# A change to a kernel

A Trainium2 kernel in raw Bass. Each change is traced through the code before it is run; then its result is given, and at the end why.

## The inputs

From the reference program:

~~~python
kernel_name = 'mk_prb_d1_jaxref_r8_989fe9'
_drawn_inputs = setup_inputs
def setup_inputs(seed: int=0):
    np.random.seed(seed)
    _w = jnp.asarray
    def _L0_attn_setup():
        import jax, jax.numpy as jnp
        import numpy as np
        H = 16
        TOPK_RATIO = 0.05
        LN_EPS = 1e-05
        def _layernorm(t, gamma, beta):
            mu = t.mean(-1, keepdims=True)
            var = t.var(-1, keepdims=True)
            return (t - mu) * jax.lax.rsqrt(var + LN_EPS) * gamma + beta
        key = jax.random.key(seed)
        ks = jax.random.split(key, 4)
        B, N, C = (2, 256, 128)
        x = jax.random.normal(ks[0], (B, N, C), dtype=jnp.float32)
        Wqkv = jax.random.normal(ks[1], (3 * C, C), dtype=jnp.float32) * (1.0 / np.sqrt(C))
        Wproj = jax.random.normal(ks[2], (C, C), dtype=jnp.float32) * (1.0 / np.sqrt(C))
        return {'x': x, 'Wqkv': Wqkv, 'bqkv': jnp.zeros((3 * C,), jnp.float32), 'q_gamma': jnp.ones((C // H,), jnp.float32), 'q_beta': jnp.zeros((C // H,), jnp.float32), 'k_gamma': jnp.ones((C // H,), jnp.float32), 'k_beta': jnp.zeros((C // H,), jnp.float32), 'alpha': jnp.full((H,), 0.5, jnp.float32), 'Wproj': Wproj, 'bproj': jnp.zeros((C,), jnp.float32)}
    _L0_attn_in = _L0_attn_setup()
    def _L0_ffn_setup():
        import jax, jax.numpy as jnp
        import numpy as np
        NUM_OPS, B, T, D = (8, 8, 64, 128)
        key = jax.random.key(seed)
        k1, k2, k3, k4 = jax.random.split(key, 4)
        x = jax.random.normal(k1, (B, T, D), dtype=jnp.float32)
        W = jax.random.normal(k2, (NUM_OPS, D, D), dtype=jnp.float32) * 0.02
        b = jnp.zeros((NUM_OPS, D), dtype=jnp.float32)
        logits = 0.001 * jax.random.normal(k3, (NUM_OPS,), dtype=jnp.float32)
        u = jax.random.uniform(k4, (NUM_OPS,), dtype=jnp.float32, minval=1e-06, maxval=1.0 - 1e-06)
        return {'x': x, 'W': W, 'b': b, 'logits': logits, 'u': u}
    _L0_ffn_in = _L0_ffn_setup()
    _d = {'L0_attn_x': _L0_attn_in['x'], 'L0_attn_Wqkv': _L0_attn_in['Wqkv'], 'L0_attn_bqkv': _L0_attn_in['bqkv'], 'L0_attn_q_gamma': _L0_attn_in['q_gamma'], 'L0_attn_q_beta': _L0_attn_in['q_beta'], 'L0_attn_k_gamma': _L0_attn_in['k_gamma'], 'L0_attn_k_beta': _L0_attn_in['k_beta'], 'L0_attn_alpha': _L0_attn_in['alpha'], 'L0_attn_Wproj': _L0_attn_in['Wproj'], 'L0_attn_bproj': _L0_attn_in['bproj'], 'L0_ffn_W': _L0_ffn_in['W'], 'L0_ffn_b': _L0_ffn_in['b'], 'L0_ffn_logits': _L0_ffn_in['logits'], 'L0_ffn_u': _L0_ffn_in['u']}
    _x0 = _d['L0_attn_x']
    _d['L0_attn_x'] = jax.random.normal(jax.random.fold_in(jax.random.key(seed), 1), (32, 256, 128), dtype=_x0.dtype)
    del _x0
    return _d
def setup_inputs(seed=0):
    import zlib
    import numpy as np
    out = dict(_drawn_inputs(seed))
    spreads = {'L0_attn_bqkv': (0.0, 0.1),
     'L0_attn_q_gamma': (1.0, 0.2),
     'L0_attn_q_beta': (0.0, 0.1),
     'L0_attn_k_gamma': (1.0, 0.2),
     'L0_attn_k_beta': (0.0, 0.8),
     'L0_attn_alpha': (0.5, 0.6),
     'L0_attn_bproj': (0.0, 0.1),
     'L0_ffn_b': (0.0, 0.1)}
    factors = {}
    for name, (base, spread) in spreads.items():
        noise = np.random.default_rng([zlib.crc32(name.encode()), seed]).standard_normal(out[name].shape)
        drawn = base * np.exp(spread * noise) if base else spread * noise
        out[name] = jnp.asarray(drawn.astype(out[name].dtype))
    for name, factor in factors.items():
        out[name] = (out[name] * factor).astype(out[name].dtype)
    return out
~~~

## The kernel

This version passes the check below. Parts that the changes do not touch are left out, as marked.

~~~python
from contextlib import ExitStack
import numpy as np
import concourse.bass as bass
from concourse import mybir
F32 = mybir.dt.float32
BF16 = mybir.dt.bfloat16
ALU = mybir.AluOpType
ACT = mybir.ActivationFunctionType
AX_X = mybir.AxisListType.X
P = 128
H = 16
D = 8
C = H * D
N = 256
NT = N // P
TOPK = max(1, int(N * 0.05))
LN_EPS = 1e-5
SUM_EPS = 1e-8
SHARE_MIN = 1e-20
Z_EPS = 1e-6
SIDE_SCALE = float(np.float32(D) ** -0.25)
UNITS = H // 2
TILES = 4
QUADS = H // 4
VW = 32
VA = D + 1
REMOVED = -1.0
HUGE = float(2 ** 40)
PARTS = 3
SLOTS = [(0, 0), (0, 1), (0, 2), (1, 0), (1, 1), (1, 2), (2, 0), (2, 1)]
SLOTS_OF = ((slice(0, 3), slice(3, 6), slice(6, 8)), (slice(0, 8, 3), slice(1, 8, 3), slice(2, 8, 3)))
ROWS = len(SLOTS) * D
POOL_TILES = (3, 2, 4, 3, 4, 3, 3, 2)
POOL_SUM = sum(POOL_TILES)
POOL_UPTO = tuple(sum(POOL_TILES[:v]) for v in range(UNITS + 1))
RING = 8
FIRST = 4
XRING = 4
STEPS = 5
GROUPS = 2 * NT * H
def wait(engine, semaphore, value):
    if isinstance(value, int) and value <= 0:
        return None
    return engine.wait_ge(semaphore, value)
def wait_alone(engine, semaphore, value, passed):
    w = wait(engine, semaphore, value)
    if w is not None:
        w.then_inc(passed, 1)
def build(nc, x, Wqkv, bqkv, q_gamma, q_beta, k_gamma, k_beta, alpha, Wproj, bproj, W, bW, logits, u, y):
    B = x.shape[0]
    OPS = W.shape[0]
    assert x.shape[1:] == (N, C) and 2 * ROWS == P
    for side in range(2):
        for p in range(PARTS):
            assert [parts[side] for parts in SLOTS[SLOTS_OF[side][p]]] == [p] * sum(parts[side] == p for parts in SLOTS)
    scratch = nc.dram_tensor("part_slots", (2, H * ROWS, N), BF16, kind="Internal").ap()
    x_t = x.rearrange("b (t p) c -> b p t c", p=P)
    y_t = y.rearrange("b (t p) c -> b p t c", p=P)
    def exists(batch):
        return not isinstance(batch, int) or 0 <= batch < B
    with ExitStack() as ctx:
        def sb(name, shape, dt=F32):
            return ctx.enter_context(nc.sbuf_tensor(name, shape, dt))
        def ps(name, shape, dt=F32):
            return ctx.enter_context(nc.psum_tensor(name, shape, dt))
        def sem(name):
            return ctx.enter_context(nc.semaphore(name))
        ident = sb("ident", [P, P])
        minus_huge = sb("minus_huge", [P, P], BF16)
        minus_one = sb("minus_one", [P, P], BF16)
        gather = sb("gather", [P, P])
        eps_ident = sb("eps_ident", [P, P])
        own_head = sb("own_head", [P, H, VA])
        ones_row = sb("ones_row", [1, P])
        eps_row = sb("eps_row", [1, H, VA])
        w_in = sb("w_in", [P, 4, P])
        w_qk = sb("w_qk", [P, 2 * C])
        w_v = sb("w_v", [P, C])
        w_proj = sb("w_proj", [P, C])
        w_mean = sb("w_mean", [P, 2 * H])
# ... lines 81 to 98 left out
        x_sb = sb("x_sb", [P, 2, NT, C])
# ... lines 100 to 102 left out
        rsqrt = sb("rsqrt", [P, 4, GROUPS + NT])
        x_shift = sb("x_shift", [P, 2, NT])
        xn = sb("xn", [P, NT, C])
# ... lines 106 to 122 left out
        v_aug = sb("v_aug", [P, 2, NT, H, VW])
# ... lines 124 to 130 left out
        sums_rec, lin_rec, k_rec = (over_rec[:, i * NT * H:(i + 1) * NT * H] for i in range(3))
        lin = sb("lin", [P, 2, NT, C])
        x_res = sb("x_res", [P, NT, C])
        top = sb("top", [P, 2, TILES, 9])
        drop = sb("drop", [P, 2, TILES, 9])
        e8 = sb("e8", [P, 2, TILES, 8])
        next8 = sb("next8", [P, RING, TILES, 8])
        rest = sb("rest", [P, TILES, N])
        e = sb("e", [P, RING, TILES, N])
        below = sb("below", [P, RING, TILES, N], BF16)
        kept = sb("kept", [P, 4, 2, NT, N])
        z = sb("z", [P, 2, NT, H])
        oT = sb("oT", [P, 2, QUADS, N])
        o_sparse = sb("o_sparse", [P, NT, C])
        osT = sb("osT", [P, N])
        out_sb = sb("out_sb", [P, NT, C])
        score_ps = ps("score_ps", [P, 2, 2, NT, N])
        turn_ps = ps("turn_ps", [P, 2, NT, N])
        pv_ps = ps("pv_ps", [P, 512])
        work_ps = ps("work_ps", [P, 512])
        names = """wqk_loaded wvp_loaded bq_loaded gb_loaded gate_loaded ops_loaded even_x_loaded odd_x_loaded res_loaded y_stored
            pool_const pool_step gather_ready ident_ready setup_p setup_q gate_step
            wqk_copied w_vpT wvp_copied wqk_ready bqk_ready gb_ready gate_diff gate_logs mix_ready wv_ready bv_ready head_ready bout_ready
            scores_ready top_ready rest_ready next_ready drop_ready e8_ready waits_passed
            exp_done below_pool below_act turn_ready turn_copied pv_ready pv_copied
            x_stats x_mean rsqrt_step rsqrt_ready newton xn_ready
            w_xT xT_copied w_qk_ready sq_ready sq_step raw_ready ss_ready
            n_step qkn_ready w_qkT w_rest part_ready slots_written first_loaded slots_loaded
            dmax_ready dsub_ready dexp_ready ksum_step ksum_ready over_logs over_ready feat_ready
            w_v_ready v_copied w_kv kv_ready w_qfT qfT_copied w_lin lin_copied lin_ready
            w_turn sums_copied eps_ready osp_ready w_osT osT_copied w_out y_ready""".split()
        s = {n: sem(n) for n in names}
        x_loaded = (s["even_x_loaded"], s["odd_x_loaded"])
        block = ctx.enter_context(nc.Block())
        def iterations(engine, body):
            for it in range(-2, B + 2):
                body(it, it % 2, it % XRING)
        @block.sync
        def _(sp):
            sp.dma_start(x_sb[:, 0], x_t[0]).then_inc(x_loaded[0], 16)
            sp.dma_start(b_row[:, :], bqkv.partition_broadcast(PARTS)).then_inc(s["bq_loaded"], 16)
            sp.dma_start(mix[:, 0, :], alpha.partition_broadcast(P)).then_inc(s["gate_loaded"], 16)
# ... lines 173 to 175 left out
            sp.dma_start(w_in[:, 3, :], Wproj).then_inc(s["wvp_loaded"], 16)
            sp.dma_start(x_sb[:, 1], x_t[1]).then_inc(x_loaded[1], 16)
            for i, (g_in, b_in) in enumerate(((q_gamma, q_beta), (k_gamma, k_beta))):
                sp.dma_start(gamma_in[:, i, :], g_in.partition_broadcast(P)).then_inc(s["gb_loaded"], 16)
# ... lines 180 to 183 left out
            def store(it):
                if exists(it - 2):
                    wait_alone(sp, s["y_ready"], it - 1, s["waits_passed"])
                    sp.dma_start(y_t[it - 2], out_sb[:]).then_inc(s["y_stored"], 16)
            def body(it, par, xr):
# ... lines 189 to 195 left out
                if exists(it + 1):
# ... lines 197 to 208 left out
                    for units, loaded in ((slice(0, FIRST), "first_loaded"), (slice(FIRST, UNITS), "slots_loaded")):
                        for side, dst in enumerate((q_slots, k_slots)):
                            sp.dma_start(dst[:, nxt, units],
                                         scratch[side].rearrange("(g p) n -> p g n", p=P)[:, units]).then_inc(
                                             s[loaded], 16)
                store(it)
# ... lines 215 to 217 left out
        def _(pool):
            def select(out, op, fill, base_, pattern, mult, n):
                pool.wait_ge(s["pool_step"], n)
                return nc.gpsimd.affine_select(out=out, in_=out, compare_op=op, fill=fill, base=base_,
                                               pattern=pattern, channel_multiplier=mult)
            nc.gpsimd.memset(ident[:], 0.0).then_inc(s["pool_step"], 1)
            select(ident[:], ALU.not_equal, 1.0, 0, [[-1, P]], 1, 1).then_inc(s["ident_ready"], 1)
            nc.gpsimd.memset(minus_huge[:], 0.0).then_inc(s["pool_step"], 1)
            nc.gpsimd.memset(own_head[:], 1.0).then_inc(s["pool_step"], 1)
            nc.gpsimd.memset(ones_row[:], 1.0).then_inc(s["pool_const"], 1)
            nc.gpsimd.memset(ones3[:], 1.0).then_inc(s["gather_ready"], 1)
            nc.gpsimd.memset(v_aug[:], 0.0).then_inc(s["pool_step"], 1)
            select(minus_huge[:], ALU.not_equal, -HUGE, 0, [[-1, P]], 1, 4).then_inc(s["pool_const"], 1)
            select(own_head[:], ALU.is_ge, 0.0, 0, [[-D, H], [0, VA]], 1, 4).then_inc(s["pool_step"], 1)
            select(own_head[:], ALU.is_ge, 0.0, D - 1, [[D, H], [0, VA]], -1, 5).then_inc(s["pool_const"], 1)
            for par in range(2):
                nc.gpsimd.memset(v_aug[:, par, :, :, D:VA], 1.0).then_inc(s["pool_const"], 1)
            nc.gpsimd.memset(top[:], 0.0).then_inc(s["pool_const"], 1)
            nc.gpsimd.memset(eps_row[:], 0.0).then_inc(s["pool_step"], 1)
            pool.wait_ge(s["pool_step"], 6)
            nc.gpsimd.memset(eps_row[:, :, D:VA], Z_EPS).then_inc(s["pool_const"], 1)
            nc.gpsimd.memset(gather[:], 0.0).then_inc(s["pool_step"], 1)
            nc.gpsimd.memset(minus_one[:], 0.0).then_inc(s["pool_step"], 1)
            used = gather[:, 0:4 * VA].rearrange("p (j e) -> p j e", e=VA)
            spare = gather[:, 4 * VA:].rearrange("p (j e) -> p j e", e=VW - VA)
            select(used, ALU.not_equal, 1.0, 0, [[-VW, 4], [-1, VA]], 1, 7).then_inc(s["gather_ready"], 1)
            select(spare, ALU.not_equal, 1.0, -VA, [[-VW, 4], [-1, VW - VA]], 1, 7).then_inc(s["gather_ready"], 1)
            select(minus_one[:], ALU.not_equal, -1.0, 0, [[-1, P]], 1, 8).then_inc(s["gather_ready"], 1)
            pool.wait_ge(s["pool_const"], 7)
            gb = gamma[:].rearrange("p a h d -> p (a h d)")
            bb = beta[:].rearrange("p a h d -> p (a h d)")
            def halves(ap):
                return ap.rearrange("p (t f) -> p t f", t=NT)
            def heads(ap):
                return ap.rearrange("p (g d) -> p g d", d=D)
            def spread(ap):
                return ap.unsqueeze(2).to_broadcast([P, NT * 2 * H, D])
            def refine(it):
                lo = 0 if exists(it + 1) else GROUPS
                hi = GROUPS + NT if exists(it + 2) else GROUPS
                n = STEPS * (it + 2)
                v, r, half, out = (rsqrt[:, i, lo:hi] for i in range(4))
                pool.wait_ge(s["rsqrt_ready"], 2 * (it + 3))
                nc.gpsimd.tensor_tensor(half, half, v, ALU.mult).then_inc(s["newton"], 1)
                wait_alone(pool, s["newton"], n + 1, s["waits_passed"])
                nc.gpsimd.tensor_scalar(half, half, -1.0, 1.5, ALU.mult, ALU.add).then_inc(s["newton"], 1)
                pool.wait_ge(s["newton"], n + 2)
                nc.gpsimd.tensor_tensor(out, r, half, ALU.mult).then_inc(s["newton"], 1)
            def shift(it):
                n = STEPS * (it + 2)
                pool.wait_ge(s["newton"], n + 3)
                nc.gpsimd.tensor_tensor(x_shift[:, 0], moments[:, GROUPS:, 0], rsqrt[:, 3, GROUPS:],
                                        ALU.mult).then_inc(s["newton"], 1)
                wait_alone(pool, s["newton"], n + 4, s["waits_passed"])
                nc.gpsimd.tensor_scalar(x_shift[:, 1], x_shift[:, 0], -1.0, None, ALU.mult).then_inc(s["newton"], 1)
            def normalise(it, n):
                if n == 0:
                    pool.wait_ge(s["raw_ready"], it + 2)
                    pool.wait_ge(s["newton"], STEPS * (it + 2) + 3)
                    nc.gpsimd.tensor_tensor(heads(qk_a[:]), heads(qk_raw[:]), spread(rsqrt[:, 3, 0:GROUPS]),
                                            ALU.mult).then_inc(s["n_step"], 1)
                else:
                    pool.wait_ge(s["n_step"], 2 * (it + 1) + n)
                    dst, src, other, op, done = (
                        (qk_b, qk_a, gb, ALU.mult, "n_step"), (qkn, qk_b, bb, ALU.add, "qkn_ready"))[n - 1]
                    nc.gpsimd.tensor_tensor(halves(dst[:]), halves(src[:]),
                                            other.unsqueeze(1).to_broadcast([P, NT, 2 * C]),
                                            op).then_inc(s[done], 1)
            step = [0]
            def setup(ins):
                step[0] += 1
                ins.then_inc(s["setup_q"], 1)
                pool.wait_ge(s["setup_q"], step[0])
            def stage_shares():
# ... lines 292 to 316 left out
                nc.gpsimd.tensor_tensor(v4, v4, mix[:, 3, :].unsqueeze(2).to_broadcast([P, H, D]),
                                        ALU.mult).then_inc(s["wv_ready"], 1)
                nc.gpsimd.tensor_scalar(eps_ident[:], ident[:], SUM_EPS, None, ALU.mult).then_inc(s["eps_ready"], 1)
            def body(it, par, xr):
                nxt = 1 - par
                for u_ in range(UNITS):
# ... lines 323 to 325 left out
                    if exists(it):
                        q = u_ % 2
                        wait(pool, s["e8_ready"], g - 1)
                        wait_alone(pool, s["top_ready"], TILES * (g + 1), s["waits_passed"])
                        nc.gpsimd.tensor_tensor(drop[:, q], top[:, q], top[:, q, :, 1:2].to_broadcast(
                            [P, TILES, 9]), ALU.subtract).then_inc(s["drop_ready"], 1)
                    if u_ == 0 and it >= 0 and exists(it + 1):
                        pool.wait_ge(s["sq_ready"], it + 2)
                        src = qk_sq[:].rearrange("p (g d) -> p g d", d=D)
                        for i, (dst, w) in enumerate(((sq_half[:], 4), (sq_quarter[:], 2),
                                                      (moments[:, 0:GROUPS, 1:2], 1))):
                            if i:
                                pool.wait_ge(s["sq_step"], 2 * it + i)
                            nc.gpsimd.tensor_tensor(dst, src[:, :, 0:w], src[:, :, w:2 * w], ALU.add).then_inc(
                                s["sq_step" if i < 2 else "ss_ready"], 1)
                            src = dst
                    if u_ == 2 and it >= 0 and exists(it + 1):
                        normalise(it, 1)
                    if u_ == 3 and it >= 0 and exists(it + 1):
                        normalise(it, 2)
                    if exists(it if u_ >= 2 else it - 1):
                        r = (u_ - 2) % RING
                        for t in range(POOL_TILES[r]):
                            wait_alone(pool, s["next_ready"], TILES * (g - 2) + t + 1, s["waits_passed"])
                            nc.gpsimd.tensor_scalar(below[:, r, t, :], e[:, r, t, :],
                                                    next8[:, r, t, TOPK - 9:TOPK - 8], None,
                                                    ALU.is_lt).then_inc(s["below_pool"], 1)
                    if u_ == 1 and it >= 0 and (exists(it + 1) or exists(it + 2)):
                        refine(it)
                    if u_ == 1 and it >= 0 and exists(it + 1):
                        normalise(it, 0)
                    if u_ == 3 and it >= 0 and exists(it + 1):
                        pool.wait_ge(s["dmax_ready"], it + 2)
                        nc.gpsimd.tensor_tensor(heads(d_sub[:]), heads(qkn[:]), spread(d_max[:]),
                                                ALU.subtract).then_inc(s["dsub_ready"], 1)
                    if u_ == 4 and it >= -1 and exists(it + 2):
                        shift(it)
                    if u_ == 0 and exists(it - 1):
                        pool.wait_ge(s["over_ready"], it + 1)
                        nc.gpsimd.tensor_tensor(lin[:, nxt].rearrange("p t (h d) -> p (t h) d", d=D),
                                                lin_raw[:, :, 0:D],
                                                lin_rec.unsqueeze(2).to_broadcast([P, NT * H, D]),
                                                ALU.mult).then_inc(s["lin_ready"], 1)
                    if u_ == 5 and exists(it + 1):
                        pool.wait_ge(s["dexp_ready"], it + 2)
                        src = qk_exp[:, nxt, :, 1, :].rearrange("p t (h d) -> p t h d", d=D)
                        for i, (dst, w) in enumerate(((k_half[:], 4), (k_quarter[:], 2),
                                                      (k_sum.unsqueeze(2), 1))):
                            if i:
                                pool.wait_ge(s["ksum_step"], 2 * (it + 1) + i)
                            dst = dst.rearrange("p (t h) w -> p t h w", t=NT)
                            nc.gpsimd.tensor_tensor(dst, src[:, :, :, 0:w], src[:, :, :, w:2 * w], ALU.add).then_inc(
                                s["ksum_step" if i < 2 else "ksum_ready"], 1)
                            src = dst
                    if u_ == 7 and exists(it + 1):
                        pool.wait_ge(s["over_ready"], it + 2)
                        pool.wait_ge(s["dexp_ready"], it + 2)
                        nc.gpsimd.tensor_tensor(k_feat[:].rearrange("p t (h d) -> p t h d", d=D),
                                                qk_exp[:, nxt, :, 1, :].rearrange("p t (h d) -> p t h d", d=D),
                                                k_rec.rearrange("p (t h) -> p t h", t=NT).unsqueeze(3).to_broadcast(
                                                    [P, NT, H, D]), ALU.mult).then_inc(s["feat_ready"], 1)
                    if u_ == 7 and exists(it - 1):
                        pool.wait_ge(s["over_ready"], it + 2)
                        nc.gpsimd.tensor_tensor(o_sparse[:].rearrange("p t (h d) -> p (t h) d", d=D),
                                                sums_sb[:, :, 0:D],
# ... lines 391 to 396 left out
            def setup(ins):
                step[0] += 1
                ins.then_inc(s["setup_p"], 1)
                dve.wait_ge(s["setup_p"], step[0])
# ... lines 401 to 413 left out
            def newton(cols, n):
                v, r, half, out = (rsqrt[:, i, cols] for i in range(4))
                dve.wait_ge(s["rsqrt_ready"], 2 * (n // STEPS + 1))
                nc.vector.tensor_tensor(half, half, v, ALU.mult).then_inc(s["newton"], 1)
                alone(s["newton"], n + 1)
                nc.vector.tensor_scalar(half, half, -1.0, 1.5, ALU.mult, ALU.add).then_inc(s["newton"], 1)
                dve.wait_ge(s["newton"], n + 2)
                nc.vector.tensor_tensor(out, r, half, ALU.mult).then_inc(s["newton"], 1)
# ... lines 422 to 455 left out
            def stage_squares():
                dve.wait_ge(s["sq_ready"], 1)
                nc.vector.tensor_reduce(moments[:, 0:GROUPS, 1], qk_sq[:].rearrange("p (g d) -> p g d", d=D), AX_X, ALU.add).then_inc(
                    s["ss_ready"], 1)
            def stage_normalise():
                newton(slice(0, GROUPS + NT), STEPS)
                def heads(ap):
                    return ap.rearrange("p (g d) -> p g d", d=D)
                def halves(ap):
                    return ap.rearrange("p (t f) -> p t f", t=NT)
                def spread(ap):
                    return ap.unsqueeze(2).to_broadcast([P, NT * 2 * H, D])
# ... lines 468 to 495 left out
            def stage_select():
                dve.wait_ge(s["ops_loaded"], 16 * 3)
                for dst, src, n in ((w_sel, w_ops, P), (b_sel, b_ops, PARTS)):
                    setup(nc.vector.tensor_tensor(src[:], src[:], gate[0:n, 8, :].unsqueeze(2).to_broadcast([n, OPS, C]),
                                                  ALU.mult))
                    setup(nc.vector.tensor_tensor(src[:, 0:4], src[:, 0:4], src[:, 4:8], ALU.add))
                    setup(nc.vector.tensor_tensor(src[:, 0:2], src[:, 0:2], src[:, 2:4], ALU.add))
                    setup(nc.vector.tensor_tensor(dst[:], src[:, 0], src[:, 1], ALU.add))
            def stage_out_bias():
                setup(nc.vector.tensor_tensor(b_out[:], b_out[:], b_sel[:], ALU.add))
                in_parts(b_out[:], slice(3 * C, 4 * C)).then_inc(s["bout_ready"], 1)
            def alone(semaphore, value):
                wait_alone(dve, semaphore, value, s["waits_passed"])
            def body(it, par, xr):
                nxt = 1 - par
                def largest(g, q, t):
                    alone(s["scores_ready"], g + 1)
                    nc.vector.max(top[:, q, t, 1:9], score_ps[:, q, t // 2, t % 2, :]).then_inc(s["top_ready"], 1)
                def remove(u_, t):
                    g1 = it * UNITS + u_ - 1
                    wait(dve, s["next_ready"], TILES * (g1 - 1) + t + 1)
                    alone(s["e8_ready"], g1 + 1)
                    nc.vector.match_replace(rest[:, t, :], e8[:, (u_ - 1) % 2, t, :], e[:, (u_ - 1) % RING, t, :],
                                            REMOVED).then_inc(s["rest_ready"], 1)
                def following(u_, t):
                    alone(s["rest_ready"], TILES * (it * UNITS + u_ - 1) + t + 1)
                    nc.vector.max(next8[:, (u_ - 1) % RING, t, :], rest[:, t, :]).then_inc(s["next_ready"], 1)
# ... lines 523 to 584 left out
        def _(act):
# ... lines 586 to 591 left out
            def stage_gate():
                act.wait_ge(s["gate_diff"], 1)
                act.wait_ge(s["gate_loaded"], 16 * 3)
                nc.scalar.activation(gate[:, 9, :], gate[:, 3, :], ACT.Exp,
                                     accum_out=gate[:, 5, 0:1]).then_inc(s["gate_step"], 1)
                nc.scalar.activation(gate[:, 10, :], gate[:, 1, :], ACT.Ln).then_inc(s["gate_step"], 1)
                nc.scalar.activation(mix[:, 1, :], mix[:, 0, :], ACT.Exp, scale=-1.0).then_inc(s["gate_logs"], 1)
                act.wait_ge(s["gate_step"], 2)
                nc.scalar.activation(gate[:, 5, 1:2], gate[:, 5, 0:1], ACT.Ln)
                nc.scalar.activation(gate[:, 6, :], gate[:, 10, :], ACT.Ln, scale=-1.0).then_inc(s["gate_logs"], 1)
# ... lines 602 to 620 left out
            def over_range(it):
                first = 0 if exists(it - 1) else 1 if exists(it) else 2
                last = 3 if exists(it + 1) else 2 if exists(it) else 1
                return first * NT * H, last * NT * H
            def body(it, par, xr):
                nxt = 1 - par
                for u_ in range(UNITS):
# ... lines 628 to 645 left out
                    if u_ == 3 and exists(it):
                        act.wait_ge(s["w_lin"], it + 1)
                        wait(act, s["lin_ready"], it)
                        nc.scalar.copy(lin_raw.rearrange("p g e -> p (g e)"), work_ps[:, 0:NT * H * VA]).then_inc(
                            s["lin_copied"], 1)
                    if u_ == 4 and exists(it + 1):
                        act.wait_ge(s["w_qkT"], it + 2)
                        wait(act, s["slots_written"], 16 * 2 * PARTS * (it + 1))
                        nc.scalar.copy(part[:, 0], work_ps[:].rearrange("p (a n) -> p a n", a=2)).then_inc(
                            s["part_ready"], 1)
                    if u_ == 6 and exists(it + 1):
# ... lines 657 to 660 left out
                    if exists(it):
                        act.wait_ge(s["drop_ready"], g + 1)
                        if u_ == 0:
                            wait(act, s["w_turn"], it - 1)
                        wait(act, s["turn_ready"], g - RING + 1)
                        for t in range(TILES):
                            nc.scalar.activation(e[:, u_ % RING, t, :], score_ps[:, u_ % 2, t // 2, t % 2, :], ACT.Exp,
                                                 bias=drop[:, u_ % 2, t, 0:1],
                                                 accum_out=z[:, par, t % 2, 2 * u_ + t // 2:2 * u_ + t // 2 + 1]
                                                 ).then_inc(s["exp_done"], 1)
                        nc.scalar.activation(e8[:, u_ % 2], drop[:, u_ % 2, :, 1:9], ACT.Exp).then_inc(s["e8_ready"], 1)
                    if exists(it if u_ >= 2 else it - 1):
                        r = (u_ - 2) % RING
                        act.wait_ge(s["next_ready"], TILES * (g - 1))
                        for t in range(POOL_TILES[r], TILES):
                            nc.scalar.activation(below[:, r, t, :], e[:, r, t, :], ACT.Relu, scale=-1.0,
                                                 bias=next8[:, r, t, TOPK - 9:TOPK - 8]).then_inc(s["below_act"], 1)
                    if u_ % 2 == 0 and exists(it if u_ >= 6 else it - 1):
                        act.wait_ge(s["pv_ready"], it * QUADS + (u_ - 6) // 2 + 1)
                        if u_ == 6:
                            wait(act, s["w_turn"], it - 1)
                        nc.scalar.copy(oT[:, par if u_ >= 6 else nxt, (u_ - 6) // 2 % 4], pv_ps[:, 0:N]).then_inc(
                            s["pv_copied"], 1)
                    if u_ == 5 and exists(it - 1):
                        act.wait_ge(s["w_turn"], it)
                        wait(act, s["osp_ready"], it - 1)
                        nc.scalar.copy(sums_sb.rearrange("p g e -> p (g e)"), pv_ps[:, 0:NT * H * VA]).then_inc(
                            s["sums_copied"], 1)
                    if u_ == 0 and exists(it):
                        act.wait_ge(s["w_qfT"], it + 1)
                        wait(act, s["w_lin"], it)
                        nc.scalar.copy(qfT[:], work_ps[:, 0:N]).then_inc(s["qfT_copied"], 1)
                    if u_ in (4, 5) and exists(it + 1):
                        p = u_ - 3
                        act.wait_ge(s["w_rest"], 2 * (it + 1) + p)
                        nc.scalar.copy(part[:, p], work_ps[:].rearrange("p (a n) -> p a n", a=2)).then_inc(
                            s["part_ready"], 1)
                    if u_ == (5 if it == -1 else 4) and exists(it + 1):
                        act.wait_ge(s["dsub_ready"], it + 2)
                        nc.scalar.activation(qk_exp[:, nxt].rearrange("p t a c -> p (t a c)"), d_sub[:], ACT.Exp,
                                             scale=1.0 / SIDE_SCALE).then_inc(s["dexp_ready"], 1)
                    if u_ == 3 and exists(it - 2):
                        act.wait_ge(s["w_out"], it - 1)
                        wait(act, s["y_stored"], 16 * (it - 2))
                        nc.scalar.copy(out_sb[:], pv_ps[:, 0:NT * C].rearrange("p (t c) -> p t c", t=NT)).then_inc(
                            s["y_ready"], 1)
                    if u_ == 5 and exists(it + 2):
                        act.wait_ge(s["newton"], STEPS * (it + 3))
                        wait(act, s["w_xT"], it + 3)
                        for t in range(NT):
                            nc.scalar.activation(xn[:, t], x_sb[:, par, t], ACT.Identity, scale=rsqrt[:, 3, GROUPS + t:GROUPS + t + 1],
                                                 bias=x_shift[:, 1, t:t + 1]).then_inc(s["xn_ready"], 1)
                    if u_ == 6 and it >= -1 and (exists(it + 1) or exists(it) or exists(it - 1)):
                        if exists(it + 1):
                            act.wait_ge(s["ksum_ready"], it + 2)
                        if exists(it):
                            act.wait_ge(s["lin_copied"], it + 1)
                        if exists(it - 1):
# ... lines 719 to 722 left out
                    if u_ == 6 and exists(it + 2):
                        act.wait_ge(s["w_xT"], it + 4)
                        nc.scalar.copy(xnT[:, (xr + 2) % XRING], work_ps[:, 0:N]).then_inc(s["xT_copied"], 1)
                    if u_ == 7 and exists(it + 2):
                        act.wait_ge(s["w_qk_ready"], it + 3)
                        nc.scalar.activation(qk_sq[:], work_ps[:], ACT.Square,
                                             scale=float(D ** -0.5)).then_inc(s["sq_ready"], 1)
                        wait(act, s["n_step"], 2 * (it + 2))
                        nc.scalar.copy(qk_raw[:], work_ps[:]).then_inc(s["raw_ready"], 1)
                    if (it, u_) == (-2, 7):
                        act.wait_ge(s["w_vpT"], 1)
                        nc.scalar.copy(w_v[:], pv_ps[:, 0:C])
                        nc.scalar.copy(w_proj[:], pv_ps[:, C:2 * C]).then_inc(s["wvp_copied"], 1)
            iterations(act, body)
        @block.tensor
        def _(pe):
# ... lines 739 to 744 left out
            def body(it, par, xr):
                nxt = 1 - par
                def scores(u_):
# ... lines 748 to 751 left out
                    if v_ == FIRST:
                        pe.wait_ge(s["slots_loaded"], 32 * (it + 1))
                    wait_alone(pe, s["exp_done"], TILES * (g1 - 1), s["waits_passed"])
                    for t in range(TILES):
                        hh, nt = t // 2, t % 2
# ... lines 757 to 760 left out
                def turn(u_):
                    g2 = it * UNITS + u_ - 4
                    r = (u_ - 4) % RING
                    batch = it if u_ >= 4 else it - 1
                    pe.wait_ge(s["below_pool"], POOL_SUM * batch + POOL_UPTO[r + 1])
                    wait(pe, s["below_act"], (UNITS * TILES - POOL_SUM) * batch + TILES * (r + 1) - POOL_UPTO[r + 1])
                    wait(pe, s["turn_copied"], g2)
                    for hh in range(2):
                        for nt in range(NT):
                            t = 2 * hh + nt
                            for mc in range(NT):
                                dst = turn_ps[:, hh, mc, nt * P:(nt + 1) * P]
                                keys = slice(mc * P, (mc + 1) * P)
                                mm(dst, e[:, r, t, keys], ident[:], start=True, stop=False, is_transpose=True)
                                last = mm(dst, below[:, r, t, keys], minus_huge[:], start=False, stop=True)
                    last.then_inc(s["turn_ready"], 1)
                def product(u_):
                    quad = it * QUADS + (u_ - 6) // 2
                    side = par if u_ >= 6 else nxt
                    q = (u_ - 6) // 2 % 4
                    pe.wait_ge(s["turn_copied"], 2 * (quad + 1))
                    wait(pe, s["pv_copied"], quad)
                    if u_ == 6:
                        wait(pe, s["sums_copied"], it)
                    if u_ == 2 and exists(it - 2):
                        pe.wait_ge(s["osT_copied"], it - 1)
                    if u_ == 4 and exists(it - 2):
                        pe.wait_ge(s["y_ready"], it - 1)
                    for mc in range(NT):
                        for j in range(4):
                            v_ = 2 * q + j // 2
                            last = mm(pv_ps[32 * j:32 * (j + 1), 0:N], v_aug[:, side, mc, 4 * q + j, :],
                                      kept[:, v_ % 4, j % 2, mc, :], start=(mc == 0), stop=(mc == NT - 1),
                                      tile_position=(0, 32 * j))
                    last.then_inc(s["pv_ready"], 1)
                def sums():
                    pe.wait_ge(s["pv_copied"], QUADS * it)
                    for t in range(NT):
                        for q in range(QUADS):
                            at = (t * QUADS + q) * 4 * VA
                            mm(pv_ps[:, at:at + 4 * VA], oT[:, nxt, q, t * P:(t + 1) * P], gather[:, 0:4 * VA],
                               start=(t == 0 and q == 0), stop=False, skip_group_check=True)
                    if it == 1:
                        pe.wait_ge(s["eps_ready"], 1)
                    for t in range(NT):
                        over_t = pv_ps[:, t * H * VA:(t + 1) * H * VA].rearrange("p (h e) -> p h e", e=VA)[:, :, D]
                        last = mm(over_t, eps_ident[:], z[:, nxt, t, :], start=False, stop=True, skip_group_check=True)
                    last.then_inc(s["w_turn"], 1)
                def remainder(p):
                    pe.wait_ge(s["part_ready"], PARTS * (it + 1) + p + 1)
                    mm(work_ps[:], minus_one[:], part[:, p].rearrange("p a n -> p (a n)"), start=False,
                       stop=True, skip_group_check=True).then_inc(s["w_rest"], 1)
                def early(u_):
# ... lines 814 to 816 left out
                            pe.wait_ge(s["raw_ready"], it + 2)
                        else:
                            pe.wait_ge(s["v_copied"], it + 1)
                        for t in range(NT):
                            last = nc.tensor.transpose(work_ps[:, t * P:(t + 1) * P], qk_exp[:, par, t, 0, :], ident[:])
                        last.then_inc(s["w_qfT"], 1)
                    if u_ == 1 and exists(it - 2):
                        pe.wait_ge(s["osp_ready"], it - 1)
                        pe.wait_ge(s["lin_ready"], it - 1)
                        pe.wait_ge(s["pv_copied"], QUADS * it - 2 if exists(it - 1) else QUADS * B)
                        for t in range(NT):
                            dst = pv_ps[:, t * P:(t + 1) * P]
                            mm(dst, o_sparse[:, t, :], ident[:], start=True, stop=False, is_transpose=True)
                            last = mm(dst, lin[:, par, t, :], ident[:], start=False, stop=True, is_transpose=True)
                        last.then_inc(s["w_osT"], 1)
                    if u_ == 3 and exists(it - 2):
                        pe.wait_ge(s["osT_copied"], it - 1)
                        pe.wait_ge(s["pv_copied"], QUADS * it - 1 if exists(it - 1) else QUADS * B)
                        pe.wait_ge(s["bout_ready"], 1)
                        pe.wait_ge(s["res_loaded"], 16 * (it - 1))
                        for t in range(NT):
                            dst = pv_ps[:, t * C:(t + 1) * C]
                            mm(dst, ident[:], x_res[:, t, :], start=True, stop=False)
                            mm(dst, xnT[:, (xr - 2) % XRING, t * P:(t + 1) * P], w_sel[:], start=False, stop=False)
                            mm(dst, ones3[:], bias3[:, 3 * C:4 * C], start=False, stop=False)
                            last = mm(dst, osT[:, t * P:(t + 1) * P], w_proj[:], start=False, stop=True)
                        last.then_inc(s["w_out"], 1)
# ... lines 844 to 851 left out
                            dst = work_ps[:, t * C:(t + 1) * C]
                            mm(dst, xnT[:, (xr + 1) % XRING, t * P:(t + 1) * P], w_v[:], start=True, stop=False)
                            last = mm(dst, ones3[:], bias3[:, 2 * C:3 * C], start=False, stop=True)
                        last.then_inc(s["w_v_ready"], 1)
                    if u_ == 7 and exists(it + 2):
                        pe.wait_ge(s["xT_copied"], it + 4)
                        if it == -2:
                            pe.wait_ge(s["wqk_ready"], 1)
                            pe.wait_ge(s["pool_const"], 7)
                            pe.wait_ge(s["gather_ready"], 4)
                        for t in range(NT):
                            dst = work_ps[:, t * 2 * C:(t + 1) * 2 * C]
                            mm(dst, xnT[:, (xr + 2) % XRING, t * P:(t + 1) * P], w_qk[:], start=True, stop=False)
                            if it == -2 and t == 0:
                                pe.wait_ge(s["bqk_ready"], 1)
                            last = mm(dst, ones3[:], bias3[:, 0:2 * C], start=False, stop=True)
                        last.then_inc(s["w_qk_ready"], 1)
                def late(u_):
                    if u_ == 1 and exists(it):
# ... lines 871 to 884 left out
                    if u_ == 3 and exists(it + 1):
                        wait(pe, s["lin_copied"], it + 1)
                        pe.wait_ge(s["qkn_ready"], it + 2)
                        for side in range(2):
# ... lines 889 to 903 left out
                def other_weights():
                    pe.wait_ge(s["wvp_loaded"], 16 * 2)
                    for i in range(2):
                        last = nc.tensor.transpose(pv_ps[:, i * P:(i + 1) * P], w_in[:, 2 + i, :], ident[:])
                    last.then_inc(s["w_vpT"], 1)
# ... lines 909 to 922 left out
_NAMES = ["L0_attn_x", "L0_attn_Wqkv", "L0_attn_bqkv", "L0_attn_q_gamma", "L0_attn_q_beta", "L0_attn_k_gamma",
          "L0_attn_k_beta", "L0_attn_alpha", "L0_attn_Wproj", "L0_attn_bproj", "L0_ffn_W", "L0_ffn_b",
          "L0_ffn_logits", "L0_ffn_u"]
def kernel(**inputs):
# ... lines 927 to 930 left out
    for name in _NAMES:
        a = np.ascontiguousarray(inputs[name])
        arrays[f"in_{name}"] = a
        args.append(nc.dram_tensor(f"in_{name}", a.shape, mybir.dt.from_np(a.dtype), kind="ExternalInput").ap())
    shape = arrays["in_L0_attn_x"].shape
    args.append(nc.dram_tensor("out_y", shape, F32, kind="ExternalOutput").ap())
# ... lines 937 to 940 left out
~~~

## The check

Each version is built for the chip and then run in the instruction-level simulator with its race detector on. The run must end, and the outputs must be finite and agree with the reference within bounds. A version can fail by a data race, a semaphore race, a deadlock, NaN or inf, wrong values, a read of memory that it has not written, or a refusal by the build. The simulator fills memory that was never written with NaN and refuses most reads of bytes that still belong to an earlier tile. The race detector takes semaphore waits and drains, with what follows from them, as order. Queue order serves between TensorE's matmuls and transposes, except in the row-tile case below; on another engine it does not order a compute instruction's write after an earlier compute instruction's read, whatever the distance. It also counts as data races, when nothing orders them, two engines on one PSUM bank and 32-partition quadrant, reads included; two matmuls from different row tiles of one tiling mode into one bank and quadrant; and two Pool instructions in which different Q7 cores both read or both write the same 16 partitions, the cores being counted from each operand's start partition. A wait on an engine's compute instruction covers its earlier compute instructions. Most reads of SBUF or PSUM bytes last written under another tensor's name are refused, padding included.

## Change 1, to the kernel above

~~~diff
--- before.py
+++ after.py
@@ -30,7 +30,7 @@
 SLOTS = [(0, 0), (0, 1), (0, 2), (1, 0), (1, 1), (1, 2), (2, 0), (2, 1)]
 SLOTS_OF = ((slice(0, 3), slice(3, 6), slice(6, 8)), (slice(0, 8, 3), slice(1, 8, 3), slice(2, 8, 3)))
 ROWS = len(SLOTS) * D
-POOL_TILES = (3, 2, 4, 3, 4, 3, 3, 2)
+POOL_TILES = (3, 3, 3, 3, 3, 3, 3, 3)
 POOL_SUM = sum(POOL_TILES)
 POOL_UPTO = tuple(sum(POOL_TILES[:v]) for v in range(UNITS + 1))
 RING = 8
@@ -68,7 +68,7 @@
         ident = sb("ident", [P, P])
         minus_huge = sb("minus_huge", [P, P], BF16)
         minus_one = sb("minus_one", [P, P], BF16)
-        gather = sb("gather", [P, P])
+        gather = sb("gather", [P, 4 * VA])
         eps_ident = sb("eps_ident", [P, P])
         own_head = sb("own_head", [P, H, VA])
         ones_row = sb("ones_row", [1, P])
@@ -137,10 +137,11 @@
         next8 = sb("next8", [P, RING, TILES, 8])
         rest = sb("rest", [P, TILES, N])
         e = sb("e", [P, RING, TILES, N])
+        gap = sb("gap", [P, 2, TILES, N], BF16)
         below = sb("below", [P, RING, TILES, N], BF16)
         kept = sb("kept", [P, 4, 2, NT, N])
         z = sb("z", [P, 2, NT, H])
-        oT = sb("oT", [P, 2, QUADS, N])
+        oT = sb("oT", [P, 2, QUADS // 2, 2, N])
         o_sparse = sb("o_sparse", [P, NT, C])
         osT = sb("osT", [P, N])
         out_sb = sb("out_sb", [P, NT, C])
@@ -152,7 +153,7 @@
             pool_const pool_step gather_ready ident_ready setup_p setup_q gate_step
             wqk_copied w_vpT wvp_copied wqk_ready bqk_ready gb_ready gate_diff gate_logs mix_ready wv_ready bv_ready head_ready bout_ready
             scores_ready top_ready rest_ready next_ready drop_ready e8_ready waits_passed
-            exp_done below_pool below_act turn_ready turn_copied pv_ready pv_copied
+            exp_done gap_step below_pool below_act turn_ready turn_copied pv_ready pv_copied
             x_stats x_mean rsqrt_step rsqrt_ready newton xn_ready
             w_xT xT_copied w_qk_ready sq_ready sq_step raw_ready ss_ready
             n_step qkn_ready w_qkT w_rest part_ready slots_written first_loaded slots_loaded
@@ -238,10 +239,8 @@
             nc.gpsimd.memset(eps_row[:, :, D:VA], Z_EPS).then_inc(s["pool_const"], 1)
             nc.gpsimd.memset(gather[:], 0.0).then_inc(s["pool_step"], 1)
             nc.gpsimd.memset(minus_one[:], 0.0).then_inc(s["pool_step"], 1)
-            used = gather[:, 0:4 * VA].rearrange("p (j e) -> p j e", e=VA)
-            spare = gather[:, 4 * VA:].rearrange("p (j e) -> p j e", e=VW - VA)
+            used = gather[:].rearrange("p (j e) -> p j e", e=VA)
             select(used, ALU.not_equal, 1.0, 0, [[-VW, 4], [-1, VA]], 1, 7).then_inc(s["gather_ready"], 1)
-            select(spare, ALU.not_equal, 1.0, -VA, [[-VW, 4], [-1, VW - VA]], 1, 7).then_inc(s["gather_ready"], 1)
             select(minus_one[:], ALU.not_equal, -1.0, 0, [[-1, P]], 1, 8).then_inc(s["gather_ready"], 1)
             pool.wait_ge(s["pool_const"], 7)
             gb = gamma[:].rearrange("p a h d -> p (a h d)")
@@ -345,11 +344,15 @@
                         normalise(it, 2)
                     if exists(it if u_ >= 2 else it - 1):
                         r = (u_ - 2) % RING
-                        for t in range(POOL_TILES[r]):
-                            wait_alone(pool, s["next_ready"], TILES * (g - 2) + t + 1, s["waits_passed"])
-                            nc.gpsimd.tensor_scalar(below[:, r, t, :], e[:, r, t, :],
-                                                    next8[:, r, t, TOPK - 9:TOPK - 8], None,
-                                                    ALU.is_lt).then_inc(s["below_pool"], 1)
+                        half, many = u_ % 2, POOL_TILES[r]
+                        for t in range(many):
+                            pool.wait_ge(s["next_ready"], TILES * (g - 2) + t + 1)
+                            nc.gpsimd.tensor_scalar(gap[:, half, t, :], e[:, r, t, :], -1.0,
+                                                    next8[:, r, t, TOPK - 9:TOPK - 8], ALU.mult,
+                                                    ALU.add).then_inc(s["gap_step"], 1)
+                        pool.wait_ge(s["gap_step"], POOL_SUM * ((g - 2) // UNITS) + POOL_UPTO[r + 1])
+                        nc.gpsimd.tensor_scalar(below[:, r, 0:many], gap[:, half, 0:many], HUGE, 0.0, ALU.min,
+                                                ALU.max).then_inc(s["below_pool"], many)
                     if u_ == 1 and it >= 0 and (exists(it + 1) or exists(it + 2)):
                         refine(it)
                     if u_ == 1 and it >= 0 and exists(it + 1):
@@ -366,6 +369,12 @@
                                                 lin_raw[:, :, 0:D],
                                                 lin_rec.unsqueeze(2).to_broadcast([P, NT * H, D]),
                                                 ALU.mult).then_inc(s["lin_ready"], 1)
+                    if u_ == 4 and it >= -1 and exists(it + 2):
+                        pool.wait_ge(s["newton"], STEPS * (it + 3))
+                        wait(pool, s["w_xT"], it + 3)
+                        for t in range(NT):
+                            nc.gpsimd.tensor_scalar(xn[:, t], x_sb[:, par, t], rsqrt[:, 3, GROUPS + t:GROUPS + t + 1],
+                                                    x_shift[:, 1, t:t + 1], ALU.mult, ALU.add).then_inc(s["xn_ready"], 1)
                     if u_ == 5 and exists(it + 1):
                         pool.wait_ge(s["dexp_ready"], it + 2)
                         src = qk_exp[:, nxt, :, 1, :].rearrange("p t (h d) -> p t h d", d=D)
@@ -675,11 +684,11 @@
                         for t in range(POOL_TILES[r], TILES):
                             nc.scalar.activation(below[:, r, t, :], e[:, r, t, :], ACT.Relu, scale=-1.0,
                                                  bias=next8[:, r, t, TOPK - 9:TOPK - 8]).then_inc(s["below_act"], 1)
-                    if u_ % 2 == 0 and exists(it if u_ >= 6 else it - 1):
+                    if u_ in (0, 4) and exists(it - 1):
                         act.wait_ge(s["pv_ready"], it * QUADS + (u_ - 6) // 2 + 1)
-                        if u_ == 6:
-                            wait(act, s["w_turn"], it - 1)
-                        nc.scalar.copy(oT[:, par if u_ >= 6 else nxt, (u_ - 6) // 2 % 4], pv_ps[:, 0:N]).then_inc(
+                        if u_ == 0:
+                            wait(act, s["w_turn"], it - 2)
+                        nc.scalar.copy(oT[:, nxt, u_ // 4].rearrange("p a n -> p (a n)"), pv_ps[:]).then_inc(
                             s["pv_copied"], 1)
                     if u_ == 5 and exists(it - 1):
                         act.wait_ge(s["w_turn"], it)
@@ -704,9 +713,9 @@
                         wait(act, s["y_stored"], 16 * (it - 2))
                         nc.scalar.copy(out_sb[:], pv_ps[:, 0:NT * C].rearrange("p (t c) -> p t c", t=NT)).then_inc(
                             s["y_ready"], 1)
-                    if u_ == 5 and exists(it + 2):
-                        act.wait_ge(s["newton"], STEPS * (it + 3))
-                        wait(act, s["w_xT"], it + 3)
+                    if u_ == 5 and it == -2:
+                        act.wait_ge(s["newton"], STEPS)
+                        act.wait_ge(s["w_xT"], 1)
                         for t in range(NT):
                             nc.scalar.activation(xn[:, t], x_sb[:, par, t], ACT.Identity, scale=rsqrt[:, 3, GROUPS + t:GROUPS + t + 1],
                                                  bias=x_shift[:, 1, t:t + 1]).then_inc(s["xn_ready"], 1)
@@ -778,8 +787,9 @@
                     quad = it * QUADS + (u_ - 6) // 2
                     side = par if u_ >= 6 else nxt
                     q = (u_ - 6) // 2 % 4
+                    half = 1 - q % 2
                     pe.wait_ge(s["turn_copied"], 2 * (quad + 1))
-                    wait(pe, s["pv_copied"], quad)
+                    wait(pe, s["pv_copied"], quad // 2)
                     if u_ == 6:
                         wait(pe, s["sums_copied"], it)
                     if u_ == 2 and exists(it - 2):
@@ -789,16 +799,16 @@
                     for mc in range(NT):
                         for j in range(4):
                             v_ = 2 * q + j // 2
-                            last = mm(pv_ps[32 * j:32 * (j + 1), 0:N], v_aug[:, side, mc, 4 * q + j, :],
+                            last = mm(pv_ps[32 * j:32 * (j + 1), half * N:(half + 1) * N], v_aug[:, side, mc, 4 * q + j, :],
                                       kept[:, v_ % 4, j % 2, mc, :], start=(mc == 0), stop=(mc == NT - 1),
                                       tile_position=(0, 32 * j))
                     last.then_inc(s["pv_ready"], 1)
                 def sums():
-                    pe.wait_ge(s["pv_copied"], QUADS * it)
+                    pe.wait_ge(s["pv_copied"], QUADS // 2 * it)
                     for t in range(NT):
                         for q in range(QUADS):
                             at = (t * QUADS + q) * 4 * VA
-                            mm(pv_ps[:, at:at + 4 * VA], oT[:, nxt, q, t * P:(t + 1) * P], gather[:, 0:4 * VA],
+                            mm(pv_ps[:, at:at + 4 * VA], oT[:, nxt, q // 2, 1 - q % 2, t * P:(t + 1) * P], gather[:],
                                start=(t == 0 and q == 0), stop=False, skip_group_check=True)
                     if it == 1:
                         pe.wait_ge(s["eps_ready"], 1)
@@ -823,7 +833,7 @@
                     if u_ == 1 and exists(it - 2):
                         pe.wait_ge(s["osp_ready"], it - 1)
                         pe.wait_ge(s["lin_ready"], it - 1)
-                        pe.wait_ge(s["pv_copied"], QUADS * it - 2 if exists(it - 1) else QUADS * B)
+                        pe.wait_ge(s["pv_copied"], QUADS // 2 * it - 1 if exists(it - 1) else QUADS // 2 * B)
                         for t in range(NT):
                             dst = pv_ps[:, t * P:(t + 1) * P]
                             mm(dst, o_sparse[:, t, :], ident[:], start=True, stop=False, is_transpose=True)
@@ -831,7 +841,6 @@
                         last.then_inc(s["w_osT"], 1)
                     if u_ == 3 and exists(it - 2):
                         pe.wait_ge(s["osT_copied"], it - 1)
-                        pe.wait_ge(s["pv_copied"], QUADS * it - 1 if exists(it - 1) else QUADS * B)
                         pe.wait_ge(s["bout_ready"], 1)
                         pe.wait_ge(s["res_loaded"], 16 * (it - 1))
                         for t in range(NT):
@@ -858,7 +867,7 @@
                         if it == -2:
                             pe.wait_ge(s["wqk_ready"], 1)
                             pe.wait_ge(s["pool_const"], 7)
-                            pe.wait_ge(s["gather_ready"], 4)
+                            pe.wait_ge(s["gather_ready"], 3)
                         for t in range(NT):
                             dst = work_ps[:, t * 2 * C:(t + 1) * 2 * C]
                             mm(dst, xnT[:, (xr + 2) % XRING, t * P:(t + 1) * P], w_qk[:], start=True, stop=False)
~~~

### Trace

1. The hunks, in order.
- `POOL_TILES` all 3: `POOL_SUM` 24, `POOL_UPTO` 0, 3, …, 24; feeds the `below_pool` and `below_act` waits.
- `gather` becomes `[P, 36]`.
- New bf16 `gap` `[P, 2, 4, 256]`; `oT` becomes `[P, 2, 2, 2, 256]`.
- New semaphore `gap_step`.
- The `spare` select goes, with one `gather_ready` increment.
- Pool forms `below` in two stages through `gap`; `below_pool` rises by `many` at once.
- Pool writes `xn` at `u_ == 4` for `it >= -1`.
- ScalarE copies the whole `pv_ps` to `oT` at `u_` 0 and 4; `pv_copied` twice per batch.
- ScalarE writes `xn` only at `it == -2`.
- `product` writes columns `half * N`, waits `pv_copied >= quad // 2`.
- `sums` waits `2 * it`, reads the new `oT` layout.
- `w_osT` waits `2 * it - 1`; `w_out` loses its `pv_copied` wait.
- `gather_ready` wait 4 becomes 3.

2. Constants. The old sum 3+2+4+3+4+3+3+2 is also 24, so per-batch totals stand; `below_act` is 8 per batch, and `4*(r+1) - 3*(r+1)` is `r+1`, one ScalarE tile per unit. `gather_ready` increments: `ones3`, `used`, `minus_one`, three in all, matching the wait. `memset(gather[:])` covers all 36 columns before the select (`pool_step` 7). SBUF grows by 2·4·256·2 = 4096 bytes for `gap` and shrinks 368 for `gather`; `oT` keeps 8 KiB. The total cannot be formed with allocations left out.

3. The `gap` stages. Does the count match? `it=0, u_=2`: g=2, r=0, three increments, wait 24·0+3 = 3. `it=1, u_=0`: g-2 = 6, r=6, wait 21; `it=1, u_=2`: 24+3 = 27. Last, `it=32, u_=1`: g-2 = 255, 24·31+24 = 768, the total. `below_pool` goes 0, 3, 6; `turn` waits on exactly these values. The value `max(min(next - e, HUGE), 0)` equals the `Relu` form ScalarE already writes. Operands are SBUF with an fp32 pointer scalar, legal on Pool.

4. Reuse of `gap[:, half]`: read by the min/max of unit g, rewritten at unit g+2 on Pool, and queue order does not order a write after a read there. Is there a wait chain? The new write waits `next_ready >= 4*g + t + 1` (writing g+2 for g in the formula). In between, the min/max of unit g+1 waits `gap_step` for the writes of unit g+1, which Pool issued after the min/max of unit g. By the check, a wait on an engine's compute instruction covers its earlier compute instructions, so that wait covers the read of unit g and precedes the write at g+2. The chain holds.

5. `xn` on Pool. `shift(it)` at `u_ == 4` brings `newton` to 5(it+2)+5 = `STEPS * (it + 3)`, the wait value: 10 at `it=-1`. It is Pool's own increment, issued earlier in the same `u_`. `w_xT >= it + 3` orders the write after the previous transpose of `xn`, as the ScalarE version did. `xn_ready` still rises twice per iteration, from ScalarE at `it=-2` and from Pool afterwards; Pool's first write waits `w_xT >= 2`. The `xn_ready` waits and the load wait for `x_sb` are in left-out lines.

6. `pv_ps` schedule, bank of 512 fp32. For batch b: q0 at `it=b, u_=6` (half 1), q1 at `it=b+1, u_=0` (half 0), q2 at `u_=2` (half 1), q3 at `u_=4` (half 0). The copy at `u_=0`, `it=1` waits `pv_ready >= 4-3+1 = 2` (q0, q1); at `u_=4`, 4-1+1 = 4. `pv_copied` waits: quad 0 and 1 none, quad 2 and 3 wait 1, quad 4 waits 2. q1 has `start=True`; the Trainium skill, "PSUM — Partial Sum Buffer", says this clears the written-bits of the bank and leaves the data, and q0's group is complete, so columns 256–511 survive. Layout: `oT[nxt, u_//4, a]` has a=1 for q0, q2 and a=0 for q1, q3, matching `1 - q % 2`. `it=1`: q0 used `par` 0 at `it=0`; `nxt` is 0.

7. Other writers between q0 and its copy at `u_=0`: `sums` of the earlier batch and its copy `sums_copied`, which q0 waits for at `u_ == 6`. q1 follows q0 in TensorE queue order, so it is also after that copy. All 512 columns are written by q0 and q1 before the first whole-bank read.

8. Between q2 (`u_=2`, columns 256–511) and the copy at `u_=4` lies `w_out` at `u_=3`, writing columns 0–255 with `start=True`. Data of q2 is untouched. Does the removed `pv_copied` wait leave a bank conflict? ScalarE reads of the bank near it: the `u_=0` copy (`pv_copied` = 2·it−1), covered by `w_osT`'s wait at `u_=1` earlier on TensorE; the `osT` copy, covered by `osT_copied >= it - 1`. The `u_=4` copy waits `pv_ready` of q3, which follows `w_out` on TensorE. For `it=2`: `w_osT` waits 3; copies so far are `it=1` u0, u4, `it=2` u0, three. At `it=33` the wait is 64, two per batch for 32 batches.

9. The `out_sb` copy at ScalarE `u_=3` reads columns 0–255 after `w_out >= it - 1`. q2 precedes `w_out` on TensorE if `product(2)` is issued in `u_=2`; the dispatch is left out. q3 overwrites columns 0–255 only after `y_ready >= it - 1`. q2 waits `osT_copied`, so its write follows that read. `sums` waits `pv_copied >= 2*it`, the `u_=4` copy, which covers the earlier `out_sb` copy on ScalarE.

10. `oT` reuse. The `u_=0` copy at `it` writes side `nxt`, last read by `sums` at `it-2`, whose `w_turn` value is it−2: the new wait. At `it=3` it waits 1, for `sums` at `it=1`, side 0 both times. The `u_=4` copy follows that wait on the same engine.

11. Removed ScalarE waits. The `u_ == 6` and `u_ == 2` copies go with their `pv_ready` and `w_turn` waits. `z[:, par]` has its own `w_turn >= it - 1` at `u_ == 0`. The `xn` block held `newton >= 5(it+3)` and `w_xT >= it+3` on ScalarE. Later ScalarE instructions that could lean on them include the writes of `rsqrt` rows 0–2 and the `moments` readers in the left-out `rsqrt_steps`. ScalarE waits `w_xT >= it + 4` at `u_=6`, which follows `xn_ready` from Pool, itself after `newton >= 5(it+3)`, so the order is regained whenever `exists(it+2)`. Reload of `x_sb` is governed by left-out Sync lines; Pool reads it earlier than ScalarE did, after `shift`, which depends on the statistics of that load.

12. Pool `u_=4` now blocks on `w_xT >= it+3`, produced in the previous iteration, so no cycle. `product(0)` no longer waits for q0's copy, which removes a dependency. Pool partition rule: all new operands start at partition 0.

13. Weighing. No printed line shows a certain fault. Possible but unseen: a left-out wait tied to `xn_ready` or the dispatch order of `product`. The riskiest new access is `w_out` writing `pv_ps` without its `pv_copied` wait while q2's result sits in the other half; it is closed by the disjoint columns, the `w_osT` wait on `pv_copied` and `pe.wait_ge(s["y_ready"], it - 1)` before q3. The forecast is a pass.

Verdict before the run: it passes the check (chance of passing: 70 in 100).

### Result

The version passed the check.

## Why change 1 passed

A near version failed with a data race:

~~~text
PsumBankConflict: PSUM bank conflict (core 0): PE WRITE(pv_ps) and the earlier Activation READ(pv_ps) both use PSUM bank 6, partitions 0-31, and nothing orders them: the earlier instruction is Activation instruction #184 and engine PE is only synchronized with Activation instructions through #183.
Prior Instruction I-13214 : ACT TensorCopy wait:S[w_osT]>=1 out=[dt.float32@osT_set:[[256, 128], [1, 256]]] in=[dt.float32@pv_ps_set:[[512, 128], [1, 256]]]  update:S[osT_copied]++1
[cut]
~~~

From that version to this one:

~~~diff
--- before.py
+++ after.py
@@ -793,4 +793,6 @@
                     if u_ == 6:
                         wait(pe, s["sums_copied"], it)
+                    if u_ == 2 and exists(it - 2):
+                        pe.wait_ge(s["osT_copied"], it - 1)
                     if u_ == 4 and exists(it - 2):
                         pe.wait_ge(s["y_ready"], it - 1)
~~~

The most fragile place is the single bank of `pv_ps`, which now has more users alive at once. `product(2)` writes q2 with `half = 1 - q % 2` = 1, columns 256–511. The `w_osT` transposes at `u_ == 1` fill columns 0–255, and ScalarE copies them into `osT`. The columns are disjoint, but the check counts two engines on one bank and 32-partition quadrant as a race. The Trainium skill, "PSUM — Partial Sum Buffer", agrees: a different address in the same bank and quadrant still collides on the chip.

The line that keeps it right is `pe.wait_ge(s["osT_copied"], it - 1)` under `u_ == 2 and exists(it - 2)`. The near version lacks it. Its message names the earlier read as the copy waiting `S[w_osT]>=1`, so `it=2`, 256 columns into `osT`, with update `osT_copied`. The message is cut before the TensorE instruction; since the two versions differ only in this wait, the write stands behind it in TensorE's queue, and the first write there is the first matmul of `product(2)`, whose `j=0` output covers the partitions 0-31 named. Its other waits at `it=2` are `turn_copied >= 14` and `pv_copied >= 3`; by the message TensorE was synchronized only through #183, and the copy is #184.

The wait already stood in the kernel before change 1, where q2 wrote columns 0–255, and the change kept it. `w_out` carries its own `osT_copied` wait.

The trace in hindsight. The outcome was reached by sound steps. Step 9 held the deciding line: q2 waits `osT_copied`. Step 13 ranked `w_out` riskiest and did not list that wait, though step 8 names `osT_copied >= it - 1` for `w_out`.

Step 12 holds in "produced in the previous iteration": ScalarE waits `w_xT >= it + 4` at `u_ == 6` after that iteration's `xn`, so the value `it + 3` comes from iteration `it - 1`. Step 7 is wrong in placing `sums` and its copy between q0 and the `u_ == 0` copy: both come before q0, which waits `sums_copied >= it`. The order that the step draws from this wait holds.

Steps 5, 9 and 11 rested on left-out lines (`xn_ready` waits, dispatch of `product`, the ScalarE writes of `rsqrt`, reload of `x_sb`); the simulator run settles those doubts for the check.

To carry over. When a change packs two results into halves of one PSUM bank, list every ScalarE or VectorE read of that bank and find a TensorE wait before each following write; disjoint columns do not remove the need.
